# Moving the per-head Q/K weight fetch and split one head earlier, with the second unit's projection moved earlier in the prologue and one more head peeled

A Trainium2 kernel in raw Bass, reviewed for correctness before it was run.

## The reference

~~~python
import numpy as np
import jax
import jax.numpy as jnp
def _softmax(x, axis=-1):
    return jax.nn.softmax(x, axis=axis)
def _gelu(x):
    return jax.nn.gelu(x, approximate=True)
def _silu(x):
    return jax.nn.silu(x)
def _sigmoid(x):
    return jax.nn.sigmoid(x)
def _layernorm(x, axis=-1, eps=1e-05):
    m = jnp.mean(x, axis=axis, keepdims=True)
    v = jnp.var(x, axis=axis, keepdims=True)
    return (x - m) / jnp.sqrt(v + eps)
def _scatter_add(tgt, idx, src, axis=0):
    return tgt.at[idx].add(src)
def _segment_sum(src, seg, n):
    return jax.ops.segment_sum(src, seg, n)
kernel_name = 'mk_xattn_ffn_d1_seqx_r4_635667'
def setup_inputs(seed: int=0):
    np.random.seed(seed)
    _w = jnp.asarray
    def _rec_inputs():
        import jax
        import jax.numpy as jnp
        _rk = jax.random.key(seed)
        x = -0.0003929 + 0.9999 * jax.random.normal(jax.random.fold_in(_rk, 1), (2, 1024, 256), jnp.float32)
        _lenS = 1024 - jax.random.randint(jax.random.fold_in(_rk, 7), (2,), 0, max(1, 1024 // 4) + 1, jnp.int32)
        _lenS2 = 64 - jax.random.randint(jax.random.fold_in(_rk, 8), (2,), 0, max(1, 64 // 4) + 1, jnp.int32)
        _ctx_1024P = jax.random.normal(jax.random.fold_in(_rk, 11), (2, 16, 256), jnp.float32)
        _ctx_1024c = jax.random.dirichlet(jax.random.fold_in(_rk, 511), 0.3 * jnp.ones((16,), jnp.float32), (2, 64))
        _ctx_1024t = jnp.einsum('bsk,bkd->bsd', _ctx_1024c, _ctx_1024P)
        _ctx_1024t = _ctx_1024t * jax.lax.rsqrt(jnp.mean(jnp.square(_ctx_1024t)) + 1e-12) * 0.953939
        ctx_1024 = 2.81802e-05 + 1.00001 * (_ctx_1024t + 0.3 * jax.random.normal(jax.random.fold_in(_rk, 611), (2, 64, 256), jnp.float32))
        return (x, ctx_1024)
    x, ctx_1024 = _rec_inputs()
    def _L0_xattn_setup():
        import jax, jax.numpy as jnp
        import numpy as np
        B, S, C = (8, 512, 256)
        key = jax.random.key(seed)
        ks = jax.random.split(key, 9)
        scale = 1.0 / np.sqrt(C)
        return {'x1': jax.random.normal(ks[0], (B, S, C), jnp.float32), 'x2': jax.random.normal(ks[1], (B, S, C), jnp.float32), 'x3': jax.random.normal(ks[2], (B, S, C), jnp.float32), 'Wq': jax.random.normal(ks[3], (C, C), jnp.float32) * scale, 'bq': jax.random.normal(ks[4], (C,), jnp.float32) * scale, 'Wk': jax.random.normal(ks[5], (C, C), jnp.float32) * scale, 'bk': jax.random.normal(ks[6], (C,), jnp.float32) * scale, 'Wv': jax.random.normal(ks[7], (C, C), jnp.float32) * scale, 'bv': jax.random.normal(ks[8], (C,), jnp.float32) * scale}
    _L0_xattn_all = _L0_xattn_setup()
    _L0_xattn_in = {k: v for k, v in _L0_xattn_all.items() if k in ('Wq', 'bq', 'Wk', 'bk', 'Wv', 'bv')}
    del _L0_xattn_all
    def _L0_ffn_setup():
        import jax, jax.numpy as jnp
        import numpy as np
        B, T, DIM, H, DH, TOPK = (4, 512, 256, 8, 64, 3)
        key = jax.random.key(seed)
        ks = jax.random.split(key, 6)
        x = jax.random.normal(ks[0], (B, T, DIM), dtype=jnp.float32)
        sc = 1.0 / np.sqrt(DIM)
        Wq = jax.random.normal(ks[1], (DIM, H * DH), dtype=jnp.float32) * sc
        Wkv = jax.random.normal(ks[2], (DIM, 2 * H * DH), dtype=jnp.float32) * sc
        Ws = jax.random.normal(ks[3], (DIM, H), dtype=jnp.float32) * sc
        Wo = jax.random.normal(ks[4], (H, DH, DIM), dtype=jnp.float32) * (1.0 / np.sqrt(DH))
        bo = jax.random.normal(ks[5], (H, DIM), dtype=jnp.float32) * 0.01
        return {'x': x, 'Wq': Wq, 'Wkv': Wkv, 'Ws': Ws, 'Wo': Wo, 'bo': bo}
    _L0_ffn_all = _L0_ffn_setup()
    _L0_ffn_in = {k: v for k, v in _L0_ffn_all.items() if k in ('Wq', 'Wkv', 'Ws', 'Wo', 'bo')}
    del _L0_ffn_all
    return {'x': x, 'ctx_1024': ctx_1024, 'L0_xattn_Wq': _L0_xattn_in['Wq'], 'L0_xattn_bq': _L0_xattn_in['bq'], 'L0_xattn_Wk': _L0_xattn_in['Wk'], 'L0_xattn_bk': _L0_xattn_in['bk'], 'L0_xattn_Wv': _L0_xattn_in['Wv'], 'L0_xattn_bv': _L0_xattn_in['bv'], 'L0_ffn_Wq': _L0_ffn_in['Wq'], 'L0_ffn_Wkv': _L0_ffn_in['Wkv'], 'L0_ffn_Ws': _L0_ffn_in['Ws'], 'L0_ffn_Wo': _L0_ffn_in['Wo'], 'L0_ffn_bo': _L0_ffn_in['bo']}
def reference(x, ctx_1024, L0_xattn_Wq, L0_xattn_bq, L0_xattn_Wk, L0_xattn_bk, L0_xattn_Wv, L0_xattn_bv, L0_ffn_Wq, L0_ffn_Wkv, L0_ffn_Ws, L0_ffn_Wo, L0_ffn_bo):
    import jax
    import jax.numpy as jnp
    def _L0_xattn_ref(x1, x2, x3, Wq, bq, Wk, bk, Wv, bv):
        import jax, jax.numpy as jnp
        import numpy as np
        B, S, C = (8, 512, 256)
        q = jnp.einsum('bsc,dc->bsd', x1, Wq) + bq
        k = jnp.einsum('bsc,dc->bsd', x2, Wk) + bk
        v = jnp.einsum('bsc,dc->bsd', x3, Wv) + bv
        scores = jnp.einsum('bqd,bkd->bqk', q, k)
        attn = jax.nn.softmax(scores, axis=-1)
        return jnp.einsum('bqk,bkd->bqd', attn, v)
    def _L0_ffn_ref(x, Wq, Wkv, Ws, Wo, bo):
        import jax, jax.numpy as jnp
        import numpy as np
        B, T, DIM, H, DH, TOPK = (4, 512, 256, 8, 64, 3)
        b, t, _ = x.shape
        s = jax.nn.sigmoid(x @ Ws)
        vals, idx = jax.lax.top_k(s, TOPK)
        bi = jnp.arange(b)[:, None, None]
        ti = jnp.arange(t)[None, :, None]
        scores = jnp.zeros_like(s).at[bi, ti, idx].set(vals)
        q = (x @ Wq).reshape(b, t, H, DH).transpose(0, 2, 1, 3)
        kv = (x @ Wkv).reshape(b, t, 2, H, DH).transpose(2, 0, 3, 1, 4)
        k, v = (kv[0], kv[1])
        scale = DH ** (-0.5)
        attn = jax.nn.softmax(jnp.einsum('bhid,bhjd->bhij', q * scale, k), axis=-1)
        out = jnp.einsum('bhij,bhjd->bhid', attn, v)
        proj = jnp.einsum('bhtd,hde->bhte', out, Wo) + bo[None, :, None, :]
        return jnp.einsum('bhte,bth->bte', proj, scores)
    x = x + _L0_xattn_ref(_layernorm(x, axis=-1), ctx_1024, ctx_1024, L0_xattn_Wq, L0_xattn_bq, L0_xattn_Wk, L0_xattn_bk, L0_xattn_Wv, L0_xattn_bv)
    x = x + _L0_ffn_ref(_layernorm(x, axis=-1), L0_ffn_Wq, L0_ffn_Wkv, L0_ffn_Ws, L0_ffn_Wo, L0_ffn_bo)
    return x
_drawn_inputs = setup_inputs
def setup_inputs(seed=0):
    import zlib
    import numpy as np
    out = dict(_drawn_inputs(seed))
    spreads = {}
    factors = {'L0_xattn_bk': 8.0, 'L0_ffn_bo': 7.197}
    for name, (base, spread) in spreads.items():
        noise = np.random.default_rng([zlib.crc32(name.encode()), seed]).standard_normal(out[name].shape)
        drawn = base * np.exp(spread * noise) if base else spread * noise
        out[name] = jnp.asarray(drawn.astype(out[name].dtype))
    for name, factor in factors.items():
        out[name] = (out[name] * factor).astype(out[name].dtype)
    return out
~~~

## The kernel before

This version passed the check below.

Parts that the change does not touch are left out, as marked.

~~~python
from contextlib import ExitStack
import concourse.bass as bass
from concourse import mybir
P = 128
F32 = mybir.dt.float32
F32R = mybir.dt.float32r
ALU = mybir.AluOpType
ACT = mybir.ActivationFunctionType
AX = mybir.AxisListType
LN_EPS = 1e-5
TOP_K = 3
def build(nc, x, ctx_in, wq1, bq1, wk1, bk1, wv1, bv1, wq2, wkv2, ws2, wo2, bo2, out):
    B, T, C = x.shape
    KEYS = ctx_in.shape[1]
    H, DH, _ = wo2.shape
    HD = H * DH
    CC = C // P
    NT = T // P
    G = B * NT
    U = B * H
    SCALE = float(DH) ** -0.5
    HALF = 512
    NH = T // HALF
    ONES = DH
    VLO = DH + 2
    VW = 2 * DH + 2
    NPH = 4
    LAG = 2
    FIRST_MAX, GATES_AT = 6, 8
    MAX_AT = {1: ((), (0,)), 2: ((), (1,)), 3: ((2,), (3,)), 4: ((), (4,)), 5: ((5,), (6,)), 6: ((), (7,))}
    assert B == 2 and C == CC * P and B * KEYS == P and 2 * DH == P and U * NT == P and NT == 8
    base_d = nc.dram_tensor("base_d", (P, G, C), F32, kind="Internal").ap()
    v_d = nc.dram_tensor("v_d", (B, H, P, NT * DH), F32, kind="Internal").ap()
    gate_d = nc.dram_tensor("gate_d", (P, P), F32, kind="Internal").ap()
    weight_d = nc.dram_tensor("weight_d", (B, T), F32, kind="Internal").ap()
    with ExitStack() as top:
        sem_names = {}
        def sem(name):
            sem_names[name] = top.enter_context(nc.semaphore(name))
            return sem_names[name]
        def sb(name, shape, dt=F32, stack=top):
            return stack.enter_context(nc.sbuf_tensor(name, shape, dt))
# ... lines 43 to 110 left out
        psS = top.enter_context(nc.psum_tensor("psS", [P, 2, T], F32))
        psM = top.enter_context(nc.psum_tensor("psM", [P, T], F32))
        psO = top.enter_context(nc.psum_tensor("psO", [P, T], F32))
# ... lines 114 to 222 left out
        def _(sp):
# ... lines 224 to 236 left out
            sp.dma_start(wv_raw[:, :, :], wkv_heads[:, :, HD:2 * HD]).then_inc(wv_landed, 16)
            def fetch_wqk(h):
                if not (isinstance(h, int) and h == 0):
                    sp.wait_ge(wqk_split, 2 * h)
                sp.dma_start(wqk_raw[:, :, 0:DH], wq_heads[:, :, bass.ds(h * DH, DH)]).then_inc(wqk_landed, 16)
                sp.dma_start(wqk_raw[:, :, DH:2 * DH], wkv_heads[:, :, bass.ds(h * DH, DH)]).then_inc(wqk_landed, 16)
            def stack_qk(v, b):
                sp.wait_ge(stacks_free, v + 1)
                sp.wait_ge(qk_lo_kept, v + 1)
                hi, lo = qk_hi[b], qk_lo[b]
                for dst, src in ((kk[b][0:DH, :], hi[DH:P, :]), (kk[b][DH:P, :], hi[DH:P, :]),
# ... lines 248 to 260 left out
            def weigh(w, b):
                first = isinstance(w, int) and w == 0
                if not first:
                    sp.wait_ge(weight_done, w)
                sp.dma_start(gate[:, :], gate_d[bass.ds(w * NT, NT), :]).then_inc(gate_fetched, 16)
                sp.wait_ge(num_kept, w + 1)
                sp.dma_start(den[:, :], num[DH:DH + 1, :].rearrange("a (t p) -> a t p", p=P)).then_inc(den_moved, 16)
                sp.wait_ge(weight_done, w + 1)
                sp.dma_start(weight_d[b].rearrange("(t p) -> t p", p=P), weight[:, :]).then_inc(weight_stored, 16)
                sp.wait_ge(weight_stored, 16 * (w + 1))
                sp.dma_start(wide[:, :], weight_d[b:b + 1, :].broadcast_to([DH, T])).then_inc(wide_fetched, 16)
            def store_out(w, h, b):
                sp.wait_ge(out_split, 3 * (w + 1))
                for part, src in enumerate((o_hi, num)):
                    sp.dma_start(o_st[part * DH:(part + 1) * DH, b, bass.ds(h, 1), :].bitcast(F32).rearrange("p a t -> p (a t)"),
                                 src[0:DH, :].bitcast(F32)).then_inc(o_set, 16)
            fetch_wqk(0)
            stack_qk(0, 0)
            sp.wait_ge(gate_row, 1)
            sp.dma_start(gate_d, g_unitT[:, :]).then_inc(gate_stored, 16)
            sp.wait_ge(gate_stored, 16)
            sp.dma_start(logits[:, :].rearrange("h (g i) -> h g i", i=P),
                         gate_d.rearrange("(h g) i -> h g i", h=H)).then_inc(gates_back, 16)
            set_max(0, 0)
            for i in range(2):
                sp.wait_ge(v_stored[i], 16 * G // 2)
            fetch_v(0, 0, 0)
            sp.wait_ge(base_done, NT)
            sp.dma_start(base_d, x_sb[:, :, :]).then_inc(base_stored, 16)
            def head(h, first=False, last=False):
                for b in range(B):
                    u = unit(h, b)
                    if not (last and b == B - 1):
                        stack_qk(u + 1, (b + 1) % B)
                        fetch_v(u + 1, h + (b + 1) // B, (b + 1) % B)
                    if b == 0 and not last:
                        fetch_wqk(h + 1)
                    if not first:
                        if isinstance(h, int) and h == 1 and b == 0:
                            sp.wait_ge(base_stored, 16)
                        store_out(u - 2, h - 1, b)
                    if not (first and b == 0):
                        weigh(u - 1, (b + 1) % B)
                    if not (last and b == B - 1):
                        set_max(u + 1, (b + 1) % B)
            head(0, first=True)
            with sp.Fori(1, H - 1) as h:
                head(h)
            head(H - 1, last=True)
            sp.wait_ge(qk_done, U)
            for part in range(2):
                sp.dma_start(wo_raw[part * DH:(part + 1) * DH, :, :], wo2.rearrange("h d c -> d h c")).then_inc(wo_landed, 16)
            sp.dma_start(base0[:, :, :], base_d[:, 0:NT, :]).then_inc(base_fetched, 16)
            store_out(U - B, H - 1, 0)
            sp.wait_ge(lo_done, NT * U)
            sp.dma_start(base1[:, :, :], base_d[:, NT:G, :]).then_inc(base_fetched, 16)
            weigh(U - 1, (U - 1) % B)
            store_out(U - 1, H - 1, B - 1)
            for g in range(G):
                sp.wait_ge(final_done, g + 1)
                sp.dma_start(out_tiles[:, g, :], (base0, base1)[g // NT][:, g % NT, :]).then_inc(out_stored, 16)
            sp.wait_ge(out_stored, 16 * G)
        @block.gpsimd
        def _(pool):
# ... lines 325 to 327 left out
            nc.gpsimd.memset(zero[:, :], 0.0).then_inc(consts_set, 1)
            pool.wait_ge(consts_set, 3)
            nc.gpsimd.affine_select(out=ident[:, :], in_=ident[:, :], compare_op=ALU.not_equal, fill=1.0,
                                    base=0, pattern=[[-1, P]], channel_multiplier=1).then_inc(consts_done, 1)
            nc.gpsimd.affine_select(out=before[:, :, :], in_=before[:, :, :], compare_op=ALU.is_gt, fill=0.0,
                                    base=0, pattern=[[1, H], [-1, H]], channel_multiplier=0).then_inc(consts_done, 1)
            for b in range(B):
                last = nc.gpsimd.memset(v_st[b][:, :, ONES:ONES + 2].bitcast(F32), 1.0)
            last.then_inc(consts_done, 1)
            def round_to(dst, src):
                return nc.gpsimd.tensor_tensor(dst, src, zero[:, :].unsqueeze(2).broadcast_to(src.shape), ALU.add)
            def split_wqk(h):
                pool.wait_ge(wqk_landed, 32 * (h + 1))
                if not (isinstance(h, int) and h == 0):
                    pool.wait_ge(qk_done, B * h)
                round_to(wqk_hi[:, :, :], wqk_raw[:, :, :]).then_inc(wqk_split, 1)
                pool.wait_ge(wqk_split, 2 * h + 1)
                nc.gpsimd.tensor_tensor(wqk_lo[:, :, :], wqk_raw[:, :, :], wqk_hi[:, :, :], ALU.subtract).then_inc(wqk_split, 1)
            def split_v(v, b):
                pool.wait_ge(v_fetched, 16 * (v + 1))
                if not (isinstance(v, int) and v < B):
                    pool.wait_ge(pv_done, NT * (v - 1))
                round_to(v_st[b][:, :, 0:DH], v_raw[:, :, :]).then_inc(v_split, 1)
                pool.wait_ge(v_split, 2 * v + 1)
                nc.gpsimd.tensor_tensor(v_st[b][:, :, VLO:VLO + DH], v_raw[:, :, :], v_st[b][:, :, 0:DH],
                                        ALU.subtract).then_inc(v_split, 1)
            def finish(w):
                pool.wait_ge(wide_fetched, 16 * (w + 1))
                if not (isinstance(w, int) and w == 0):
                    pool.wait_ge(o_set, 32 * w)
                nc.gpsimd.tensor_tensor(o_hi[:, :], num[0:DH, :], wide[:, :], ALU.mult).then_inc(out_split, 1)
                pool.wait_ge(out_split, 3 * w + 1)
                nc.gpsimd.tensor_tensor(num[0:DH, :], num[0:DH, :], wide[:, :], ALU.mult).then_inc(out_split, 1)
                pool.wait_ge(out_split, 3 * w + 2)
                nc.gpsimd.tensor_tensor(num[0:DH, :], num[0:DH, :], o_hi[:, :], ALU.subtract).then_inc(out_split, 1)
            def store_v(g):
                pool.wait_ge(v_kept, g + 1)
                pool.dma_start(v_d[g // NT].rearrange("h p (t d) -> p h t d", d=DH)[:, :, g % NT, :],
                               v_stage[:, g % 2, :].rearrange("p (h d) -> p h d", d=DH)).then_inc(v_stored[g % 2], 16)
            nc.gpsimd.memset(bo_raw[:, :], 0.0).then_inc(bo_cleared, 1)
            split_wqk(0)
            pool.wait_ge(small_landed, 48)
            nc.gpsimd.tensor_tensor(ws_hi[:, :, :], ws_raw[:, :, :], zero[:, :].unsqueeze(2).broadcast_to([P, CC, H]),
                                    ALU.add).then_inc(ws_split, 1)
            pool.wait_ge(ws_split, 1)
            nc.gpsimd.tensor_tensor(ws_lo[:, :, :], ws_raw[:, :, :], ws_hi[:, :, :], ALU.subtract).then_inc(ws_split, 1)
            pool.wait_ge(wv_landed, 16)
            round_to(wv_hi[:, :, :], wv_raw[:, :, :]).then_inc(wv_split, 1)
            pool.wait_ge(wv_split, 1)
            nc.gpsimd.tensor_tensor(wv_lo[:, :, :], wv_raw[:, :, :], wv_hi[:, :, :], ALU.subtract).then_inc(wv_split, 1)
            nc.gpsimd.tensor_copy(bo_hi[:, :], bo_raw[:, :]).then_inc(bo_split, 1)
            pool.wait_ge(bo_split, 1)
            nc.gpsimd.tensor_tensor(bo_lo[:, :], bo_raw[:, :], bo_hi[:, :], ALU.subtract).then_inc(bo_split, 1)
            nc.gpsimd.memset(gate_st[:, :].bitcast(F32), 0.0).then_inc(bo_split, 1)
            for g in range(G):
                store_v(g)
            split_v(0, 0)
            def head(h, first=False, last=False):
                for b in range(B):
                    u = unit(h, b)
                    if b == 0 and not last:
                        split_wqk(h + 1)
                    if not (last and b == B - 1):
                        split_v(u + 1, (b + 1) % B)
                    if not (first and b == 0):
                        finish(u - 1)
            head(0, first=True)
            with pool.Fori(1, H - 1) as h:
                head(h)
            head(H - 1, last=True)
        @block.scalar
        def _(act):
            act.wait_ge(ctx_turned, 1)
            act.copy(ctxT[:, :, :], psO[:, 0:C]).then_inc(ctx_kept, 1)
            act.copy(wkT[:, :, :], psO[:, HALF:HALF + CC * C]).then_inc(ctx_kept, 1)
            act.copy(wvT[:, :, :], psM[:, 0:CC * C]).then_inc(ctx_kept, 1)
            act.wait_ge(kv1_done, 1)
            act.copy(kT1[:, :, :], psO[:, 0:C]).then_inc(kv1_kept, 1)
            act.copy(bq_col[:, :], psM[:, HALF:HALF + CC]).then_inc(kv1_kept, 1)
            act.wait_ge(v1_cleared, 1)
            for b in range(B):
                for odd in range(2):
# ... lines 410 to 435 left out
            for b in range(B):
                act.wait_ge(prob1_turned, b + 1)
                act.copy(probT[:, b, :], psO[:, b * HALF:(b + 1) * HALF]).then_inc(probT_kept, 1)
            def keep_qk_hi(z, b):
                act.wait_ge(qk_done, z + 1)
                if not (isinstance(z, int) and z < B):
                    act.wait_ge(pairs_set, 64 * (z - 1))
                    act.wait_ge(rest_set, 32 * (z - 1))
                act.copy(qk_hi[b][:, :], psM[:, :]).then_inc(qk_hi_kept, 1)
            std(2)
            for k in range(G // 4):
                keep_xT_hi(k)
            std(3)
            keep_qk_hi(0, 0)
            for k in range(G // 4, G // 2):
                keep_xT_hi(k)
            for c in range(4):
                act.wait_ge(logits_done, c + 1)
                act.copy(logits[:, c * HALF:(c + 1) * HALF], psO[0:H, (c % 2) * HALF:(c % 2 + 1) * HALF]).then_inc(logits_kept, 1)
            act.wait_ge(logits_turned, 1)
            act.activation(g_exp[:, :, :], psO[:, 0:G * H], ACT.Exp, scale=-1.0).then_inc(gate_exp, 1)
            for g in range(G):
                act.wait_ge(v_done, g + 1)
                if g >= 2:
                    act.wait_ge(v_stored[g % 2], 16 * (g // 2))
                act.copy(v_stage[:, g % 2, :], bank(g % 4)).then_inc(v_kept, 1)
                if g == GATES_AT:
                    act.wait_ge(gate_turned, 1)
                    act.copy(g_unitT[:, :], psO[:, HALF:HALF + P]).then_inc(gate_row, 1)
            keep_qk_hi(1, 1)
            def keep_num(w):
                act.wait_ge(pv_done, NT * (w + 1))
                if not (isinstance(w, int) and w == 0):
                    act.wait_ge(out_split, 3 * w)
                    act.wait_ge(den_moved, 16 * w)
                    act.wait_ge(o_set, 32 * w)
                act.copy(num[:, :], psO[0:DH + 1, :]).then_inc(num_kept, 1)
            def head(h, first=False, last=False):
                for b in range(B):
                    u = unit(h, b)
                    for t in range(NT):
                        act.wait_ge(scores_done, NT * u + t + 1)
                        if not (first and b == 0 and t < 2):
                            act.wait_ge(lo_done, NT * u + t - 1)
                        act.activation(prob[:, t % 2, :], psS[:, t % 2, :], ACT.Exp, scale=SCALE).then_inc(exp_done, 1)
                        act.wait_ge(exp_done, NT * u + t + 1)
                        if not (first and b == 0 and t < NPH):
                            act.wait_ge(pv_done, NT * u + t - NPH + 1)
                        act.copy(prob_hi[:, t % NPH, :], prob[:, t % 2, :]).then_inc(hi_done, 1)
                        if t == 0 and not last:
                            keep_qk_hi(u + 2, b)
                        if t == 1 and not (first and b == 0):
                            keep_num(u - 1)
            head(0, first=True)
            with act.Fori(1, H - 1) as h:
                head(h)
            head(H - 1, last=True)
            keep_num(U - 1)
            act.wait_ge(wo_landed, 32)
            act.copy(wo_hi[:, :, :], wo_raw[:, :, :]).then_inc(wo_split, 1)
        @block.vector
        def _(dve):
            def norm_stats(n):
                for g in range(n % B * NT, (n % B + 1) * NT):
                    if n < B and g % 4 == 0:
                        dve.wait_ge(x_in[g // 4], 16)
                    if n >= B:
                        dve.wait_ge(x1_done, G * (n % B) // B + g % NT + 1)
                    dve.bn_stats(stats[:, g, :], x_sb[:, g, :]).then_inc(stats_done, 1)
# ... lines 505 to 556 left out
            add_cross(1)
            norm_half(2)
            norm_stats(3)
            for k in range(G // 4):
                keep_xT_lo(k)
            norm_half(3)
            def keep_qk_lo(z, b):
                dve.wait_ge(qk_hi_kept, z + 1)
                dve.tensor_tensor(qk_lo[b][:, :], psM[:, :], qk_hi[b][:, :], ALU.subtract).then_inc(qk_lo_kept, 1)
            keep_qk_lo(0, 0)
            for k in range(G // 4, G // 2):
                keep_xT_lo(k)
            def find_max(v, b, t):
                dve.wait_ge(max_scores, NT * v + t + 1)
                dve.reduce_max(row_max[:, b, t:t + 1], psM[:, :], AX.X).then_inc(max_found, 1)
            def split_max(v):
                dve.wait_ge(max_turned, v + 1)
                if not (isinstance(v, int) and v == 0):
                    dve.wait_ge(max_set, 32 * v)
                dve.tensor_scalar(neg_max[:, 0, :], psM[0:NT, 0:P], -1.0, None, ALU.mult).then_inc(max_split, 1)
                dve.wait_ge(max_split, 2 * v + 1)
                dve.scalar_tensor_tensor(out=neg_max[:, 1, :], in0=psM[0:NT, 0:P], scalar=-1.0, in1=neg_max[:, 0, :],
                                         op0=ALU.mult, op1=ALU.subtract).then_inc(max_split, 1)
            dve.wait_ge(gate_exp, 1)
            dve.tensor_scalar(g_exp[:, :, :], g_exp[:, :, :], 1.0, None, ALU.add).then_inc(gate_step, 1)
            dve.wait_ge(gate_step, 1)
            dve.reciprocal(g_sig[:, :, :], g_exp[:, :, :]).then_inc(gate_step, 1)
            dve.wait_ge(gate_step, 2)
            ahead = xn[:, 0:4, :].rearrange("p g c -> p (g c)").rearrange("p (g h k) -> p g h k", h=H, k=H)
            tied = xn[:, 4:8, :].rearrange("p g c -> p (g c)").rearrange("p (g h k) -> p g h k", h=H, k=H)
            other = g_sig[:, :, :].unsqueeze(2).broadcast_to([P, G, H, H])
            own = g_sig[:, :, :].unsqueeze(3).broadcast_to([P, G, H, H])
            dve.wait_ge(xn_turned, G)
            dve.tensor_tensor(ahead, other, own, ALU.is_gt).then_inc(gate_step, 1)
            dve.tensor_tensor(tied, other, own, ALU.is_equal).then_inc(gate_step, 1)
            dve.wait_ge(gate_step, 4)
            dve.wait_ge(consts_done, 4)
            dve.tensor_tensor(tied, tied, before[:, :, :].unsqueeze(1).broadcast_to([P, G, H, H]), ALU.mult).then_inc(gate_step, 1)
            dve.wait_ge(gate_step, 5)
            dve.tensor_tensor(ahead, ahead, tied, ALU.add).then_inc(gate_step, 1)
            dve.wait_ge(gate_step, 6)
            dve.reduce_sum(g_rank[:, :, :], ahead, AX.X).then_inc(gate_step, 1)
            dve.wait_ge(gate_step, 7)
            dve.tensor_scalar(g_rank[:, :, :], g_rank[:, :, :], float(TOP_K), None, ALU.is_lt).then_inc(gate_step, 1)
# ... lines 601 to 603 left out
                              g_sig[:, :, :].rearrange("p (b t) h -> p b t h", b=B), ALU.mult).then_inc(gate_step, 1)
            for t in range(NT):
                find_max(0, 0, t)
            split_max(0)
            dve.wait_ge(gates_back, 16)
            dve.wait_ge(bo_split, 3)
            dve.tensor_copy(gate_st[0:H, :], logits[:, :]).then_inc(gate_split, 1)
            dve.wait_ge(gate_split, 1)
            dve.tensor_tensor(gate_st[32:32 + H, :], logits[:, :], gate_st[0:H, :], ALU.subtract).then_inc(gate_split, 1)
            dve.wait_ge(v_done, G)
            dve.memset(k1[1][DH:P, :].bitcast(F32), 1.0)
            dve.memset(qm[1][DH:P, :].bitcast(F32), 0.0).then_inc(stacks_free, 1)
            keep_qk_lo(1, 1)
            for r in range(G // 2):
                dve.wait_ge(bias_done, r + 1)
                two = x_sb[:, 2 * r:2 * r + 2, :]
                dve.tensor_tensor(two, psO[:, (r % 2) * HALF:(r % 2 + 1) * HALF].rearrange("p (g c) -> p g c", c=C),
                                  two, ALU.add).then_inc(base_done, 1)
            def low_part(n, t):
                dve.wait_ge(hi_done, n + 1)
                if not (isinstance(n, int) and n < 2):
                    dve.wait_ge(pv_done, n - 1)
                dve.tensor_tensor(prob_lo[:, t % 2, :], prob[:, t % 2, :], prob_hi[:, t % NPH, :], ALU.subtract).then_inc(lo_done, 1)
            def weigh(w):
                dve.wait_ge(den_moved, 16 * (w + 1))
# ... lines 629 to 633 left out
                dve.tensor_tensor(weight[:, :], rden[:, :], gate[:, :], ALU.mult).then_inc(weight_done, 1)
            def head(h, first=False, last=False):
                for b in range(B):
                    u = unit(h, b)
                    more = not (last and b == B - 1)
                    for t in range(NT):
                        ahead, behind = MAX_AT.get(t, ((), ())) if more else ((), ())
                        for m in ahead:
                            find_max(u + 1, (b + 1) % B, m)
                        if not (first and b == 0 and t == 0):
                            low_part(NT * u + t - 1, (t - 1) % NT)
                        for m in behind:
                            find_max(u + 1, (b + 1) % B, m)
                        if t == 0 and not last:
                            keep_qk_lo(u + 2, b)
                        if t == 4 and not (first and b == 0):
                            weigh(u - 1)
                        if t == 7 and more:
                            split_max(u + 1)
            head(0, first=True)
            with dve.Fori(1, H - 1) as h:
                head(h)
            head(H - 1, last=True)
            low_part(NT * U - 1, NT - 1)
            dve.wait_ge(wo_split, 1)
            dve.tensor_tensor(wo_lo[:, :, :], wo_raw[:, :, :], wo_hi[:, :, :], ALU.subtract).then_inc(wo_split, 1)
            weigh(U - 1)
            def finish_tile(g):
                dve.wait_ge(proj_done, g + 1)
                base = (base0, base1)[g // NT]
                src = final_half(g)
                dve.tensor_tensor(base[:, g % NT, :], src, base[:, g % NT, :], ALU.add).then_inc(final_done, 1)
            dve.wait_ge(base_fetched, 32)
            for g in range(NT // 2):
                finish_tile(g)
# ... lines 669 to 676 left out
        def _(pe):
# ... lines 678 to 700 left out
            for dd in range(CC):
                for cc in range(CC):
                    pe.matmul(psO[:, dd * P:(dd + 1) * P], wkT[:, cc, dd * P:(dd + 1) * P], ctxT[:, cc, :],
                              start=(cc == 0), stop=False)
                pe.matmul(psO[:, dd * P:(dd + 1) * P], bk_sb[:, dd * P:(dd + 1) * P], ones_row[:, :],
                          start=False, stop=True)
                pe.matmul(psM[:, HALF + dd:HALF + dd + 1], bq_sb[:, dd * P:(dd + 1) * P], ones_row[:, 0:1],
                          start=True, stop=True)
            for cc in range(CC):
                pe.matmul(psO[:, HALF:HALF + C], ctxT[:, cc, :], wvT[:, cc, :], start=(cc == 0), stop=False)
            pe.matmul(psO[:, HALF:HALF + C], ones_row[:, :], bv_sb[:, :], start=False, stop=True).then_inc(kv1_done, 1)
            for k in range(2):
                turn_xn(0, k)
# ... lines 714 to 725 left out
            for b in range(B):
# ... lines 727 to 730 left out
                for t in range(NT):
                    g = b * NT + t
                    for cc in range(CC):
                        mm = pe.matmul(psM[:, b * HALF + t * KEYS:b * HALF + (t + 1) * KEYS],
                                       xnT[:, cc, g * P:(g + 1) * P], foldT[:, cc, keys],
                                       start=False, stop=(t == NT - 1 and cc == CC - 1))
                mm.then_inc(sc1_done, 1)
            pe.wait_ge(v1_spread, 2 * B)
            def out1(b):
                for g in range(b * NT, (b + 1) * NT, 2):
# ... lines 741 to 743 left out
                    for odd in range(2):
                        mm = pe.matmul(pair_bank(g + odd), probT[:, b, t // 2 * P:(t // 2 + 1) * P], v1[:, b, odd, :],
                                       start=True, stop=True)
                    mm.then_inc(out1_done, 1)
            for b in range(B):
# ... lines 749 to 756 left out
            for k in range(G // 4):
                turn_xn(1, k)
            def project(z, b):
                for n, (w, xT) in enumerate(((wqk_hi, xT_hi), (wqk_hi, xT_lo), (wqk_lo, xT_hi))):
                    for cc in range(CC):
# ... lines 762 to 766 left out
            def max_tile(v, b, t):
                for half in range(NH):
                    mm = pe.matmul(psM[:, half * HALF:(half + 1) * HALF], qq[b][:, t * P:(t + 1) * P],
                                   kk[b][:, half * HALF:(half + 1) * HALF], start=True, stop=True)
                mm.then_inc(max_scores, 1)
            def turn_max(v, b):
                pe.wait_ge(max_found, NT * (v + 1))
                pe.transpose(psM[0:NT, 0:P], row_max[:, b, :], ident[:, :]).then_inc(max_turned, 1)
            pe.wait_ge(xT_lo_kept, G // 4)
            pe.wait_ge(wqk_split, 2)
            project(0, 0)
            for k in range(G // 4, G // 2):
                turn_xn(1, k)
            pe.wait_ge(xT_lo_kept, G // 2)
            pe.wait_ge(ws_split, 2)
            for c in range(4):
                if c >= 2:
                    pe.wait_ge(logits_kept, c - 1)
                for n, (w, xT) in enumerate(((ws_hi, xT_hi), (ws_hi, xT_lo), (ws_lo, xT_hi))):
                    for cc in range(CC):
                        mm = pe.matmul(psO[0:H, (c % 2) * HALF:(c % 2 + 1) * HALF], w[:, cc, :], xT[:, cc, c * HALF:(c + 1) * HALF],
                                       start=(n == 0 and cc == 0), stop=(n == 2 and cc == CC - 1))
                mm.then_inc(logits_done, 1)
            pe.wait_ge(wv_split, 2)
            for g in range(G):
                if g >= 4:
                    pe.wait_ge(v_kept, g - 3)
                terms = ((xT_hi, wv_hi), (xT_hi, wv_lo), (xT_lo, wv_hi))
                for n, (xT, w) in enumerate(terms):
                    for cc in range(CC):
                        mm = pe.matmul(bank(g % 4), xT[:, cc, g * P:(g + 1) * P], w[:, cc, :],
                                       start=(n == 0 and cc == 0), stop=(n == 2 and cc == CC - 1))
                mm.then_inc(v_done, 1)
                if g == 0:
                    pe.wait_ge(logits_kept, 4)
                    for j in range(G):
                        mm = pe.transpose(psO[:, j * H:(j + 1) * H], logits[:, j * P:(j + 1) * P], ident[0:H, 0:H])
                    mm.then_inc(logits_turned, 1)
                t = g - FIRST_MAX
                if t == 0:
                    pe.wait_ge(qk_lo_kept, 1)
                    pe.wait_ge(pairs_set, 64)
                if 0 <= t < NT:
                    if t:
                        pe.wait_ge(max_found, t)
                    max_tile(0, 0, t)
                if t == NT:
                    turn_max(0, 0)
                if g == GATES_AT:
                    pe.wait_ge(gate_step, 9)
                    pe.transpose(psO[:, HALF:HALF + P], g_unit[:, :], ident[:, :]).then_inc(gate_turned, 1)
            pe.wait_ge(max_split, 2)
            project(1, 1)
            pe.wait_ge(gate_split, 2)
            pe.wait_ge(gate_row, 1)
            for r in range(G // 2):
                if r >= 2:
                    pe.wait_ge(base_done, r - 1)
                for g in (2 * r, 2 * r + 1):
                    dst = psO[:, (r % 2) * HALF + g % 2 * C:(r % 2) * HALF + (g % 2 + 1) * C]
                    for w in (bo_hi, bo_lo):
                        mm = pe.matmul(dst, gate_st[:, g * P:(g + 1) * P], w[:, :], start=(w is bo_hi), stop=(w is bo_lo))
                mm.then_inc(bias_done, 1)
            pe.wait_ge(v_kept, G)
            def score_tile(u, b, t, first):
                if t == 0:
                    pe.wait_ge(pairs_set, 64 * (u + 1))
                    pe.wait_ge(rest_set, 32 * (u + 1))
                if not (first and t < 2):
                    pe.wait_ge(exp_done, NT * u + t - 1)
                for half in range(NH):
                    pe.matmul(psS[:, t % 2, half * HALF:(half + 1) * HALF], kk[b][:, t * P:(t + 1) * P],
                              qq[b][:, half * HALF:(half + 1) * HALF], start=True, stop=False)
                if t == 0:
                    pe.wait_ge(max_set, 32 * (u + 1))
                for half in range(NH):
                    mm = pe.matmul(psS[:, t % 2, half * HALF:(half + 1) * HALF], k1[b][:, t * P:(t + 1) * P],
                                   qm[b][:, half * HALF:(half + 1) * HALF], start=False, stop=True)
                mm.then_inc(scores_done, 1)
            def pv_tile(w, b, t, between=None):
# ... lines 847 to 855 left out
                for half in range(NH):
                    mm = pe.matmul(psO[0:DH + 2, half * HALF:(half + 1) * HALF], with_ones,
                                   hi[:, half * HALF:(half + 1) * HALF], start=(t == 0), stop=False)
                    if t == NT - 1 - LAG and half == 0:
                        mm.then_inc(stacks_free, 1)
                for half in range(NH):
                    pe.matmul(psO[0:DH, half * HALF:(half + 1) * HALF], v_lo,
                              hi[:, half * HALF:(half + 1) * HALF], start=False, stop=False)
                if between:
                    between()
                for half in range(NH):
                    mm = pe.matmul(psO[0:DH + 2, half * HALF:(half + 1) * HALF], with_ones,
                                   lo[:, half * HALF:(half + 1) * HALF], start=False, stop=(t == NT - 1))
                mm.then_inc(pv_done, 1)
            def head(h, first=False, last=False):
                for b in range(B):
                    u = unit(h, b)
                    more = not (last and b == B - 1)
                    def next_max(tiles):
                        for m in tiles:
                            if m == 0:
                                pe.wait_ge(pairs_set, 64 * (u + 2))
                                if last:
                                    pe.wait_ge(qk_lo_kept, U)
                                else:
                                    pe.wait_ge(qk_lo_kept, u + 3)
                            else:
                                pe.wait_ge(max_found, NT * (u + 1) + m)
                            max_tile(u + 1, (b + 1) % B, m)
                    for t in range(NT):
                        ahead, behind = MAX_AT.get(t, ((), ())) if more else ((), ())
                        if t == 0:
                            if not (first and b == 0):
                                pv_tile(u - 1, (b + 1) % B, NT - LAG)
                            if not last:
                                pe.wait_ge(max_split, 2 * (u + 1))
                                if b == 0:
                                    pe.wait_ge(wqk_split, 2 * (h + 2))
                                project(u + 2, b)
                            score_tile(u, b, t, first and b == 0)
                            continue
                        next_max(ahead)
                        score_tile(u, b, t, first and b == 0)
                        if t == NT - 1 and more:
                            turn_max(u + 1, (b + 1) % B)
                        if t < LAG:
                            if not (first and b == 0):
                                pv_tile(u - 1, (b + 1) % B, NT - LAG + t)
                            next_max(behind)
                        else:
                            pv_tile(u, b, t - LAG, lambda: next_max(behind))
            head(0, first=True)
            with pe.Fori(1, H - 1) as h:
                head(h)
            head(H - 1, last=True)
            for t in range(NT - LAG, NT):
                pv_tile(U - 1, B - 1, t)
            def project_out(g, heads):
                b, t = divmod(g, NT)
                for h in heads:
                    for w in (wo_hi, wo_lo):
                        mm = pe.matmul(final_half(g), o_st[:, b, h, t * P:(t + 1) * P], w[:, h, :],
                                       start=(h == 0 and w is wo_hi), stop=(h == H - 1 and w is wo_lo))
                return mm
            pe.wait_ge(wo_split, 2)
            pe.wait_ge(o_set, 32 * (U - 1))
            for g in range(NT):
# ... lines 923 to 932 left out
_INS = ['x', 'ctx_1024', 'L0_xattn_Wq', 'L0_xattn_bq', 'L0_xattn_Wk', 'L0_xattn_bk', 'L0_xattn_Wv',
        'L0_xattn_bv', 'L0_ffn_Wq', 'L0_ffn_Wkv', 'L0_ffn_Ws', 'L0_ffn_Wo', 'L0_ffn_bo']
def kernel(**inputs):
    import numpy as _np
    import concourse.bacc as _bacc
    from concourse import mybir as _mybir
    from concourse.bass_utils import run_bass_kernel_spmd as _run
    nc = _bacc.Bacc("TRN2", target_bir_lowering=False, num_devices=1)
    arrays, args = {}, []
    for name in _INS:
        a = _np.ascontiguousarray(inputs[name])
        arrays[f"in_{name}_dram"] = a
        args.append(nc.dram_tensor(f"in_{name}_dram", a.shape, _mybir.dt.from_np(a.dtype), kind="ExternalInput").ap())
    shape = inputs['x'].shape
    args.append(nc.dram_tensor("out_0_dram", shape, _mybir.dt.from_np(_np.dtype("float32")), kind="ExternalOutput").ap())
# ... lines 948 to 951 left out
~~~

## The change

The change takes the GpSimd split of the next head's Q/K weights off the path just before the projection that needs them. Head 1's weights are fetched and split during the prologue, and inside head h the kernel now prepares head h+2 instead of h+1. The single hi/lo weight buffer is free only after both projections of its current head, so unit 1's projection and its hi/lo evacuation move ahead of the gate logits. The rolled loop stops one head sooner and head H-2 is emitted separately, so that no fetch or split runs past the last head.

~~~diff
--- before.py
+++ after.py
@@ -274,8 +274,9 @@
                 for part, src in enumerate((o_hi, num)):
                     sp.dma_start(o_st[part * DH:(part + 1) * DH, b, bass.ds(h, 1), :].bitcast(F32).rearrange("p a t -> p (a t)"),
                                  src[0:DH, :].bitcast(F32)).then_inc(o_set, 16)
             fetch_wqk(0)
+            fetch_wqk(1)
             stack_qk(0, 0)
             sp.wait_ge(gate_row, 1)
             sp.dma_start(gate_d, g_unitT[:, :]).then_inc(gate_stored, 16)
             sp.wait_ge(gate_stored, 16)
@@ -286,16 +287,16 @@
                 sp.wait_ge(v_stored[i], 16 * G // 2)
             fetch_v(0, 0, 0)
             sp.wait_ge(base_done, NT)
             sp.dma_start(base_d, x_sb[:, :, :]).then_inc(base_stored, 16)
-            def head(h, first=False, last=False):
+            def head(h, first=False, last=False, ahead=True):
                 for b in range(B):
                     u = unit(h, b)
                     if not (last and b == B - 1):
                         stack_qk(u + 1, (b + 1) % B)
                         fetch_v(u + 1, h + (b + 1) // B, (b + 1) % B)
-                    if b == 0 and not last:
-                        fetch_wqk(h + 1)
+                    if b == 0 and ahead:
+                        fetch_wqk(h + 2)
                     if not first:
                         if isinstance(h, int) and h == 1 and b == 0:
                             sp.wait_ge(base_stored, 16)
                         store_out(u - 2, h - 1, b)
@@ -303,11 +304,12 @@
                         weigh(u - 1, (b + 1) % B)
                     if not (last and b == B - 1):
                         set_max(u + 1, (b + 1) % B)
             head(0, first=True)
-            with sp.Fori(1, H - 1) as h:
+            with sp.Fori(1, H - 2) as h:
                 head(h)
-            head(H - 1, last=True)
+            head(H - 2, ahead=False)
+            head(H - 1, last=True, ahead=False)
             sp.wait_ge(qk_done, U)
             for part in range(2):
                 sp.dma_start(wo_raw[part * DH:(part + 1) * DH, :, :], wo2.rearrange("h d c -> d h c")).then_inc(wo_landed, 16)
             sp.dma_start(base0[:, :, :], base_d[:, 0:NT, :]).then_inc(base_fetched, 16)
@@ -380,22 +382,25 @@
             nc.gpsimd.tensor_tensor(bo_lo[:, :], bo_raw[:, :], bo_hi[:, :], ALU.subtract).then_inc(bo_split, 1)
             nc.gpsimd.memset(gate_st[:, :].bitcast(F32), 0.0).then_inc(bo_split, 1)
             for g in range(G):
                 store_v(g)
+                if g == 0:
+                    split_wqk(1)
             split_v(0, 0)
-            def head(h, first=False, last=False):
+            def head(h, first=False, last=False, ahead=True):
                 for b in range(B):
                     u = unit(h, b)
-                    if b == 0 and not last:
-                        split_wqk(h + 1)
+                    if b == B - 1 and ahead:
+                        split_wqk(h + 2)
                     if not (last and b == B - 1):
                         split_v(u + 1, (b + 1) % B)
                     if not (first and b == 0):
                         finish(u - 1)
             head(0, first=True)
-            with pool.Fori(1, H - 1) as h:
+            with pool.Fori(1, H - 2) as h:
                 head(h)
-            head(H - 1, last=True)
+            head(H - 2, ahead=False)
+            head(H - 1, last=True, ahead=False)
         @block.scalar
         def _(act):
             act.wait_ge(ctx_turned, 1)
             act.copy(ctxT[:, :, :], psO[:, 0:C]).then_inc(ctx_kept, 1)
@@ -448,8 +453,9 @@
             std(3)
             keep_qk_hi(0, 0)
             for k in range(G // 4, G // 2):
                 keep_xT_hi(k)
+            keep_qk_hi(1, 1)
             for c in range(4):
                 act.wait_ge(logits_done, c + 1)
                 act.copy(logits[:, c * HALF:(c + 1) * HALF], psO[0:H, (c % 2) * HALF:(c % 2 + 1) * HALF]).then_inc(logits_kept, 1)
             act.wait_ge(logits_turned, 1)
@@ -461,9 +467,8 @@
                 act.copy(v_stage[:, g % 2, :], bank(g % 4)).then_inc(v_kept, 1)
                 if g == GATES_AT:
                     act.wait_ge(gate_turned, 1)
                     act.copy(g_unitT[:, :], psO[:, HALF:HALF + P]).then_inc(gate_row, 1)
-            keep_qk_hi(1, 1)
             def keep_num(w):
                 act.wait_ge(pv_done, NT * (w + 1))
                 if not (isinstance(w, int) and w == 0):
                     act.wait_ge(out_split, 3 * w)
@@ -486,10 +491,11 @@
                             keep_qk_hi(u + 2, b)
                         if t == 1 and not (first and b == 0):
                             keep_num(u - 1)
             head(0, first=True)
-            with act.Fori(1, H - 1) as h:
+            with act.Fori(1, H - 2) as h:
                 head(h)
+            head(H - 2)
             head(H - 1, last=True)
             keep_num(U - 1)
             act.wait_ge(wo_landed, 32)
             act.copy(wo_hi[:, :, :], wo_raw[:, :, :]).then_inc(wo_split, 1)
@@ -565,8 +571,9 @@
                 dve.tensor_tensor(qk_lo[b][:, :], psM[:, :], qk_hi[b][:, :], ALU.subtract).then_inc(qk_lo_kept, 1)
             keep_qk_lo(0, 0)
             for k in range(G // 4, G // 2):
                 keep_xT_lo(k)
+            keep_qk_lo(1, 1)
             def find_max(v, b, t):
                 dve.wait_ge(max_scores, NT * v + t + 1)
                 dve.reduce_max(row_max[:, b, t:t + 1], psM[:, :], AX.X).then_inc(max_found, 1)
             def split_max(v):
@@ -612,9 +619,8 @@
             dve.tensor_tensor(gate_st[32:32 + H, :], logits[:, :], gate_st[0:H, :], ALU.subtract).then_inc(gate_split, 1)
             dve.wait_ge(v_done, G)
             dve.memset(k1[1][DH:P, :].bitcast(F32), 1.0)
             dve.memset(qm[1][DH:P, :].bitcast(F32), 0.0).then_inc(stacks_free, 1)
-            keep_qk_lo(1, 1)
             for r in range(G // 2):
                 dve.wait_ge(bias_done, r + 1)
                 two = x_sb[:, 2 * r:2 * r + 2, :]
                 dve.tensor_tensor(two, psO[:, (r % 2) * HALF:(r % 2 + 1) * HALF].rearrange("p (g c) -> p g c", c=C),
@@ -650,10 +656,11 @@
                             weigh(u - 1)
                         if t == 7 and more:
                             split_max(u + 1)
             head(0, first=True)
-            with dve.Fori(1, H - 1) as h:
+            with dve.Fori(1, H - 2) as h:
                 head(h)
+            head(H - 2)
             head(H - 1, last=True)
             low_part(NT * U - 1, NT - 1)
             dve.wait_ge(wo_split, 1)
             dve.tensor_tensor(wo_lo[:, :, :], wo_raw[:, :, :], wo_hi[:, :, :], ALU.subtract).then_inc(wo_split, 1)
@@ -777,8 +784,10 @@
             project(0, 0)
             for k in range(G // 4, G // 2):
                 turn_xn(1, k)
             pe.wait_ge(xT_lo_kept, G // 2)
+            pe.wait_ge(qk_lo_kept, 1)
+            project(1, 1)
             pe.wait_ge(ws_split, 2)
             for c in range(4):
                 if c >= 2:
                     pe.wait_ge(logits_kept, c - 1)
@@ -803,9 +812,9 @@
                         mm = pe.transpose(psO[:, j * H:(j + 1) * H], logits[:, j * P:(j + 1) * P], ident[0:H, 0:H])
                     mm.then_inc(logits_turned, 1)
                 t = g - FIRST_MAX
                 if t == 0:
-                    pe.wait_ge(qk_lo_kept, 1)
+                    pe.wait_ge(qk_lo_kept, 2)
                     pe.wait_ge(pairs_set, 64)
                 if 0 <= t < NT:
                     if t:
                         pe.wait_ge(max_found, t)
@@ -815,9 +824,8 @@
                 if g == GATES_AT:
                     pe.wait_ge(gate_step, 9)
                     pe.transpose(psO[:, HALF:HALF + P], g_unit[:, :], ident[:, :]).then_inc(gate_turned, 1)
             pe.wait_ge(max_split, 2)
-            project(1, 1)
             pe.wait_ge(gate_split, 2)
             pe.wait_ge(gate_row, 1)
             for r in range(G // 2):
                 if r >= 2:
@@ -904,10 +912,11 @@
                             next_max(behind)
                         else:
                             pv_tile(u, b, t - LAG, lambda: next_max(behind))
             head(0, first=True)
-            with pe.Fori(1, H - 1) as h:
+            with pe.Fori(1, H - 2) as h:
                 head(h)
+            head(H - 2)
             head(H - 1, last=True)
             for t in range(NT - LAG, NT):
                 pv_tile(U - 1, B - 1, t)
             def project_out(g, heads):
~~~

## The check

The check is the build for the chip, then a run in the instruction-level simulator with its race detector on. The run must end, and the outputs must be finite and agree with the reference within bounds. The ways it can end:

A. it passes
B. a data race: two accesses to the same memory (SBUF, PSUM or DRAM) that nothing orders, a PSUM bank conflict among them
C. a semaphore race: a wait that different increments can meet, or an increment or clear that is not ordered with a wait and can change what the wait sees
D. deadlock or hang: instructions wait on each other for ever, whether the build finds the cycle, the simulator stops, or the run times out
E. NaN or inf turns up in an output or on the way
F. wrong values: finite, but they differ from the reference by more than the check allows
G. a read of memory that was never written or still holds another tile's data, or an access out of bounds
H. the build refuses the kernel: no space, an operand or instruction that the hardware rules do not allow, or a check of the builder such as low-precision accumulation
I. the chip stops the program with an error

## The review, before the run

Every weight buffer stays single, so the first risk is overwriting one still in use.

**`wqk_raw`.** `fetch_wqk(h)` waits on `wqk_split, 2 * h`, so both Pool reads of the previous head are finished. `fetch_wqk(1)` waits for 2. In head h, `fetch_wqk(h + 2)` waits for 2(h+2), the end of split h+1. Pool waits for `wqk_landed` at 32(h+1), and the next pair is not issued before that split ends, so increments of two heads cannot mix. Safe.

**`wqk_hi`/`wqk_lo`.** `split_wqk(1)` waits for `qk_done` 2, which is project(0,0) and project(1,1). In head h, `split_wqk(h + 2)` waits for 2(h+2), whose last projection is 2h+3, run by PE at unit 2h+1, t=0. The reader waits `wqk_split, 2 * (h + 2)` at b=0. Head 0 needs 4, supplied in the prologue; head 1 needs 6, supplied in Pool's head 0; head 6 needs 16, supplied in head 5.

**Counts.** Fetches are 0 and 1 in the prologue, 2 in head 0, and 3 to 7 in the loop over h=1..5. Splits match. That gives `wqk_landed` 256 and `wqk_split` 16. The slice at h+2=7 ends at 512, in bounds. The peeled `head(H - 2)` projects units 14 and 15, and `qk_done` reaches U=16.

**Deadlock.** At b=1 Pool now waits for a PE projection before `split_v` and `finish`. That projection follows `pv_tile(u-1, 6)` and `max_split` 2(u+1). Both depend on Pool's splits and finishes from earlier units, and on SP transfers already issued. `split_v(u+1)` already waited for `pv_done` NT*u, which PE reaches later, at t=1, so the new wait adds no cycle. SP's wait in head h concerns the first Pool operation of unit 2h-1, which nothing later in SP feeds. In the prologue, `split_wqk(1)` sits after `store_v(0)`; by then project(1,1) has been issued and `fetch_wqk(1)` waits only for split 0. No cycle.

**`psM`.** PE waits `qk_lo_kept, 1` before project(1,1), and the DVE subtraction follows ACT's copy through `qk_hi_kept`. The first maximum tile now waits `qk_lo_kept, 2`, so both evacuations precede the overwrite. Logits and their transposes use `psO`. V tiles use `bank(g % 4)`, which already ran beside `psM` maxima before the change.

**Engine order.** ACT places `keep_qk_hi(1, 1)` after the last `keep_xT_hi` and before the logits copies. DVE places `keep_qk_lo(1, 1)` after the last `keep_xT_lo` and before `gate_exp`. Both match PE. `pe.wait_ge(xT_lo_kept, G // 2)` precedes project(1,1), so batch 1's transposed inputs exist.

**Stacks.** `stack_qk(1,1)` needs `qk_lo_kept` 2 and `stacks_free` 2. The first now comes early; the second still follows the memsets of `k1[1]` and `qm[1]`, so the DMAs cannot start sooner. Overwriting `qk_hi[1]` still waits for `pairs_set` and `rest_set`.

**Least trusted place.** `qk_hi[1]` and `qk_lo[1]` are now written before the V matmuls and must survive the whole V and gate phase. The allocations are not shown, and SBUF looks shared between phases: `dve.wait_ge(v_done, G)` guards the memsets of `k1[1]` and `qm[1]`, which suggests those bytes hold V-phase data first. If the unit-1 hi/lo tiles shared bytes with `wv_hi`, `wv_lo`, `logits` or `v_stage`, this would be a race. The old placement gives little evidence either way: `psM` is busy with maxima from V tile 6 on, which may be why the projection came late. Early tiles that fit under `o_st` and the probability buffers would not force such sharing.

Numerics are unchanged: same terms, same order, same operands. Shapes and dtypes are unchanged, and the extra peeled head uses integer indices just as the last head did.

A 0.71, B 0.14, C 0.02, D 0.05, E 0.01, F 0.03, G 0.02, H 0.015, I 0.005.

Forecast: A.

## The result

The version failed with a semaphore race.

~~~text
SemaphoreRace: SP (I-115) increments semaphore 166:rest_set from 64 to 80 and is not ordered after PE (I-2717)'s wait for it >= 64, which can be met by SP (I-99) (incremented it to 48), SP (I-100) (incremented it to 64) and also by SP (I-100) (incremented it to 64) and this update: on hardware the wait may pass after either.
~~~

## The repair

A later version passed the same check. Against the failing version:

~~~diff
--- before.py
+++ after.py
@@ -809,18 +809,19 @@
                 if g == 0:
                     pe.wait_ge(logits_kept, 4)
                     for j in range(G):
                         mm = pe.transpose(psO[:, j * H:(j + 1) * H], logits[:, j * P:(j + 1) * P], ident[0:H, 0:H])
                     mm.then_inc(logits_turned, 1)
                 t = g - FIRST_MAX
                 if t == 0:
                     pe.wait_ge(qk_lo_kept, 2)
                     pe.wait_ge(pairs_set, 64)
+                    pe.wait_ge(rest_set, 32)
                 if 0 <= t < NT:
                     if t:
                         pe.wait_ge(max_found, t)
                     max_tile(0, 0, t)
                 if t == NT:
                     turn_max(0, 0)
                 if g == GATES_AT:
                     pe.wait_ge(gate_step, 9)
                     pe.transpose(psO[:, HALF:HALF + P], g_unit[:, :], ident[:, :]).then_inc(gate_turned, 1)
@@ -831,21 +832,18 @@
                 if r >= 2:
                     pe.wait_ge(base_done, r - 1)
                 for g in (2 * r, 2 * r + 1):
                     dst = psO[:, (r % 2) * HALF + g % 2 * C:(r % 2) * HALF + (g % 2 + 1) * C]
                     for w in (bo_hi, bo_lo):
                         mm = pe.matmul(dst, gate_st[:, g * P:(g + 1) * P], w[:, :], start=(w is bo_hi), stop=(w is bo_lo))
                 mm.then_inc(bias_done, 1)
             pe.wait_ge(v_kept, G)
             def score_tile(u, b, t, first):
-                if t == 0:
-                    pe.wait_ge(pairs_set, 64 * (u + 1))
-                    pe.wait_ge(rest_set, 32 * (u + 1))
                 if not (first and t < 2):
                     pe.wait_ge(exp_done, NT * u + t - 1)
                 for half in range(NH):
                     pe.matmul(psS[:, t % 2, half * HALF:(half + 1) * HALF], kk[b][:, t * P:(t + 1) * P],
                               qq[b][:, half * HALF:(half + 1) * HALF], start=True, stop=False)
                 if t == 0:
                     pe.wait_ge(max_set, 32 * (u + 1))
                 for half in range(NH):
                     mm = pe.matmul(psS[:, t % 2, half * HALF:(half + 1) * HALF], k1[b][:, t * P:(t + 1) * P],
@@ -877,18 +875,19 @@
                 mm.then_inc(pv_done, 1)
             def head(h, first=False, last=False):
                 for b in range(B):
                     u = unit(h, b)
                     more = not (last and b == B - 1)
                     def next_max(tiles):
                         for m in tiles:
                             if m == 0:
                                 pe.wait_ge(pairs_set, 64 * (u + 2))
+                                pe.wait_ge(rest_set, 32 * (u + 2))
                                 if last:
                                     pe.wait_ge(qk_lo_kept, U)
                                 else:
                                     pe.wait_ge(qk_lo_kept, u + 3)
                             else:
                                 pe.wait_ge(max_found, NT * (u + 1) + m)
                             max_tile(u + 1, (b + 1) % B, m)
                     for t in range(NT):
                         ahead, behind = MAX_AT.get(t, ((), ())) if more else ((), ())
~~~

## Which parts matter

Each of these was run through the same check:

- only the part of the repair at lines 818 to 818 (from `if 0 <= t < NT:`) of the failing version: failed with a semaphore race, as before
- only the part of the repair at lines 840 to 842 (from `if t == 0:`) of the failing version: failed with a data race ("RaceCondition: Single-core race (core 0) / READ(qm1) without proper synchronization with prior op WRITE(qm1) that updates rest_set to 64, but this READ only waited on rest_set >= 32. The prior op is SDMA packets on HWDGE queue of SP (qSPDynamicHW) engines 0,1,2,3,4,5,6,7,8,9,10,11,12,13,14,15 (#36 on engine 0). / Prior Instruction I-100 :  SP DMACopy out=[dt.float32@qm1_set:[[1024, 64], [1, 1024]]] in=[dt.float32@qk_hi1_set:[[1024, 64], [1, 1024]]] queue=qSPDynamicHW mode=Copy oob_is_err=True cce_op=AluOpType.bypass single_packet=False ant_dge_precooked=")
- only the part of the repair at lines 886 to 886 (from `if last:`) of the failing version: passed the check

## Why

**The fault.** `rest_set` gains 32 per unit from two DMAs in `stack_qk`. I-99 and I-100 bring it to 48 and 64, so they belong to unit 1. I-115, which takes 64 to 80, is the first for unit 2. PE's wait for 64 is `pe.wait_ge(rest_set, 32 * (u + 1))` with u = 1, at t = 0 of `score_tile`.

SP issues unit 2's stack after `sp.wait_ge(stacks_free, v + 1)` and `sp.wait_ge(qk_lo_kept, v + 1)`, both for 3. The third `stacks_free` comes from `pv_tile(0, 0, 5)`, which PE runs at unit 0, t = 7. The third `qk_lo_kept` follows `project(2, 0)`, at unit 0, t = 0. PE reaches its wait for 64 only at unit 1, t = 0, after both signals. I-115 may therefore add to the count before that wait, and the increments of I-100 and I-115 can stand in for those of I-99.

`pairs_set` has the same pattern but no fault: `next_max` waits `pe.wait_ge(pairs_set, 64 * (u + 2))` at unit 0, t = 1, before the `stacks_free` increment.

**Why the earlier version passed.** No run isolates this, but the code gives a chain. SP issued `fetch_wqk(1)` after unit 1's stack DMAs, on the same queue. Pool waited for it (`wqk_landed` 64), PE waited for the split (`wqk_split` 4) before `project(2, 0)`, and the third `qk_lo_kept` then released `stack_qk(2, 0)`. If the detector credits order along the 16 engines of one queue, I-99 and I-100 were complete before I-115 was issued.

The change moved `fetch_wqk(1)` ahead of `stack_qk(0, 0)`. The fetch now in that place, `fetch_wqk(2)`, is first needed on PE by `project(4, 0)` in unit 2. The implicit order was lost, although no line naming `rest_set` was edited.

**The repair.** The added `pe.wait_ge(rest_set, 32 * (u + 2))` in `next_max` is the cure; alone it passes. At unit u, t = 1, PE now sees both rest DMAs of unit u+1. Only at t = 7 does it give the `stacks_free` that releases unit u+2's DMAs. This is real ordering for every unit from 1 on, and not mere silence. It should add no cycle: the same `stack_qk` call already had to run for the `pairs_set` wait beside it.

The wait added before `if 0 <= t < NT:` covers unit 0 and alone leaves the semaphore race. Removing the two waits from `score_tile` is not part of the cure. Alone it gives a data race on `qm1`, because PE's only direct wait for unit 1's rest DMAs is gone. With the other two lines in place those waits are redundant.

**Not settled.** The detector's rule on queue order is inferred. One sign fits it: in the removal-only run the tool named `qm1` and not `qm0`, though PE had no printed `rest_set` wait before unit 0's reads. Whether later units of the failing version would also be reported is not run.

## On a chip

It could do harm. The skill's page on DMA says that when two DMAs in flight share a semaphore, early engine completions of the later one can fill the count, and that stale data was seen on trn2; here PE could read rows of `qm[1]`, which I-100 writes, that have not landed, and perhaps rows of `k1[1]`, whose load is not printed. The window is narrow, because an engine would have to lag through most of unit 0, and no chip run is shown.

## The review in hindsight

The forecast was A, with 0.02 on C; the fault was missed. The step that fell short is the one that begins "**Stacks.** `stack_qk(1,1)` needs `qk_lo_kept` 2 and `stacks_free` 2." Its sentences are true, but they ask whether unit 1's DMAs can start too early and whether `qk_hi[1]` is overwritten too early, not whether unit 2's increments can reach `rest_set` before PE's wait for unit 1. Whether increments of two rounds can mix was asked of `wqk_landed` and not of `rest_set`.

The printed code was enough to raise the doubt. `rest_set` has one PE wait per unit, in `score_tile`, and it comes after the `stacks_free` increment in `pv_tile` that releases the next stack two units on. `pairs_set` has an earlier wait in `next_max`, and the contrast is visible.

The review also checked that each moved `fetch_wqk` still met its own buffer's waits. It did not ask what other DMAs its completion may have been vouching for in its old place behind the stack DMAs.

The place named as least trusted, possible sharing of SBUF by `qk_hi[1]` and `qk_lo[1]`, was not the fault: the repaired version leaves that placement alone and passes.

## What to carry to other kernels

When a DMA or the wait on it is moved, list what its completion was ordering besides its own buffer, since a transfer queued behind others may be all that stood for their landing. For each semaphore that several DMAs feed in turn, check that the consumer's wait for one round comes before the signal that lets the producer issue a later round, or that the later round is issued only after something it follows has waited for the earlier round to be complete. Where two semaphores serve the same hand-over, compare where their waits stand: here `pairs_set` was waited for early and `rest_set` late, and the late one is the one the tool reported.
